# A change to a kernel

A Trainium2 kernel in raw Bass. Each change is traced through the code before it is run; then its result is given, and at the end why.

## The inputs

From the reference program:

~~~python
kernel_name = 'mk_prb_d2_jaxref_r8_6e8930'
~~~

The reference program's inputs, by name, type and shape:

~~~text
L0_attn_x: float32 [4, 512, 128]
L0_attn_wq: float32 [128, 128]
L0_attn_wk: float32 [128, 128]
L0_attn_wv: float32 [128, 128]
L0_attn_wa: float32 [128, 256]
L0_attn_wg: float32 [128, 128]
L0_attn_wo: float32 [128, 128]
L0_attn_rms_scale: float32 [128]
L0_ffn_wqkv: float32 [24, 128]
L0_ffn_w1: float32 [8, 704, 128]
L0_ffn_w2: float32 [8, 128, 352]
L1_attn_A_log: float32 [128, 16]
L1_attn_B_mat: float32 [128, 16]
L1_attn_C_mat: float32 [128, 16]
L1_attn_D_vec: float32 [128]
L1_attn_W_dt: float32 [128, 128]
L1_attn_b_dt: float32 [128]
L1_ffn_router_w: float32 [128, 64]
L1_ffn_router_b: float32 [64]
L1_ffn_w1: float32 [64, 128, 32]
L1_ffn_b1: float32 [64, 32]
L1_ffn_w2: float32 [64, 32, 128]
L1_ffn_b2: float32 [64, 128]
L1_ffn_sw1: float32 [2, 128, 256]
L1_ffn_sb1: float32 [2, 256]
L1_ffn_sw2: float32 [2, 256, 128]
L1_ffn_sb2: float32 [2, 128]
~~~

## The kernel

This version passes the check below. Parts that the changes do not touch are left out, as marked.

~~~python
import math
from contextlib import ExitStack
import concourse.bass as bass
from concourse import mybir
ALU = mybir.AluOpType
ACT = mybir.ActivationFunctionType
AX = mybir.AxisListType.X
F32 = mybir.dt.float32
F32R = mybir.dt.float32r
BF16 = mybir.dt.bfloat16
P = 128
TB = 512
# ... lines 13 to 16 left out
class Chain:
    def __init__(self, eng, sem, at=0):
        self.eng, self.sem, self.base, self.n = eng, sem, at, 0
    def __call__(self, ins):
        ins.then_inc(self.sem, 1)
        self.n += 1
        self.wait()
    def wait(self):
        self.eng.wait_ge(self.sem, self.base + self.n)
def program(nc, x, wq, wk, wv, wa, wg, wo, rms_scale, wqkv, w1, w2, A_log, B_mat, C_mat, D_vec, W_dt, b_dt,
            router_w, router_b, rw1, rb1, rw2, rb2, sw1, sb1, sw2, sb2, out):
    NB, T, D = x.shape
    NTOK = NB * T
    NT = NTOK // P
    TPB = TB // P
    E0, F2, _ = w1.shape
    F = F2 // 2
    FT = [(s, min(P, F - s)) for s in range(0, F, P)]
    NF = len(FT)
# ... lines 36 to 43 left out
    NTILE = NTOK * TOPK // P + E0 - 1
# ... lines 45 to 47 left out
    assert D == P and T == TB and NS == NG and E0 == 2 * NB and NF == 3
# ... lines 49 to 52 left out
    normed = nc.dram_tensor("normed", (NTOK, D), F32).ap()
    parts = nc.dram_tensor("parts", (NTOK * TOPK + NTILE * P, D), F32).ap()
    with ExitStack() as ctx:
# ... lines 56 to 61 left out
        ones = sb("ones", [P, TB])
# ... lines 63 to 78 left out
        def here():
            return (nc.sbuf_base + 31) // 32 * 32
        def over(base, limit):
            offset = base
            def place(name, shape, dt=F32):
                nonlocal offset
                t = nc.alloc_sbuf_tensor_at(name, shape, dt, offset=offset)
                offset += (math.prod(shape[1:]) * 4 + 31) // 32 * 32
                assert offset <= limit, (name, offset, limit)
                return t
            return place
        res = sb("res", [P, NT, P])
        base = here()
        xn_tok = sb("xn_tok", [P, NT, P])
        held = over(base, nc.sbuf_base)
        kept = [held(f"kept_{n}", [P, TB]) for n in range(4)]
        base = here()
        xr_tok = sb("xr_tok", [P, NT, P])
        qkv_t = over(base, nc.sbuf_base)("qkv_t", [3 * E0, NTOK])
        loaded = over(base, nc.sbuf_base)
        x_tile = [loaded(f"x_tile_{r}", [P, D]) for r in range(XRING)]
        base = here()
        xn_hi = sb("xn_hi", [P, NTOK], F32R)
        xn_lo = sb("xn_lo", [P, NTOK], F32R)
        in_tiles = over(base, nc.sbuf_base)
        xt_hi = [in_tiles(f"xt_hi_{r}", [P, P], F32R) for r in range(TRING)]
        xt_lo = [in_tiles(f"xt_lo_{r}", [P, P], F32R) for r in range(TRING)]
        t_sil = [in_tiles(f"t_sil_{r}", [P, F]) for r in range(2)]
        t_hid = [in_tiles(f"t_hid_{r}", [P, NF * P]) for r in range(TRING)]
        t_hid_t = [in_tiles(f"t_hid_t_{r}", [P, NF * P]) for r in range(2)]
        t_out = [in_tiles(f"t_out_{r}", [P, P]) for r in range(ORING)]
        slot_hot = over(base, nc.sbuf_base)("slot_hot", [P, NSEL, P])
        base = here()
        xr_hi = sb("xr_hi", [P, NTOK], F32R)
        xr_lo = sb("xr_lo", [P, NTOK], F32R)
        both = over(base, nc.sbuf_base)("both", [P, NT, TOPK, P])
        turning = over(base, nc.sbuf_base)
        turn_k = [turning(f"turn_k_{r}", [P, TB]) for r in range(2)]
        turn_th = [turning(f"turn_th_{r}", [P, TB]) for r in range(2)]
        turn_sin, turn_cos, turn_two = (turning(f"turn_{n}", [P, TB]) for n in ("sin", "cos", "two"))
        theta_mask = turning("theta_mask", [P, TB])
        stats = sb("stats", [P, NT, 6])
        mv = sb("mv", [P, NT, 2])
        nrm = sb("nrm", [P, 6, NT])
        qkv = sb("qkv", [P, NT, 3 * E0])
        base = here()
        pair = sb("pair", [P, NT, E0 * E0])
        held = over(base, nc.sbuf_base)
        kept += [held(f"kept_{n}", [P, TB]) for n in range(4, 6)]
        base = here()
        pair2 = sb("pair2", [P, NT, E0 * E0])
        held = over(base, nc.sbuf_base)
        kept += [held(f"kept_{n}", [P, TB]) for n in range(6, 8)]
        proj_raw = over(base, nc.sbuf_base)("proj_raw", [P, 6, P])
# ... lines 133 to 143 left out
        slot, slot_n, slot_p, slot_w = (sb(f"slot_{n}", [P, TOPK, NT]) for n in ("at", "n", "p", "w"))
        per_e = sb("per_e", [P, 5, E0])
        per_t = sb("per_t", [P, 4, NT])
        counts = sb("counts", [1, 2, NTILE])
        above = sb("above", [1, NTILE, E0])
        tile_e = sb("tile_e", [1, NTILE], mybir.dt.int32)
        base = here()
        at_all = sb("at_all", [P, 12, TB])
        at = {n: at_all[:, i, :] for i, n in enumerate((
# ... lines 153 to 163 stand in the diff
        sw1_lo = shared("sw1_lo", [P, ES, HS], F32R)
        sw2_sb = shared("sw2_sb", [P, NSH, P])
        sel = nc.alloc_sbuf_tensor_at("sel", [P, NG * P], BF16, offset=base + 4 * TB * 4)
        base = here()
        w_hi = sb("w_hi", [P, E0, F2], F32R)
        w_lo = sb("w_lo", [P, E0, F2], F32R)
        w_out = sb("w_out", [P, E0, NF, P])
        later = over(base, nc.sbuf_base)
        DECS = 3
        dec = [later(f"dec_{j}", [P, NTOK]) for j in range(DECS)]
        state = [later(f"state_{k}", [P, NTOK // 2]) for k in range(4)]
        hid = later("hid", [P, 2, NF, TB])
        sil = later("sil", [P, 2, TB])
        base = here()
        dt_t = sb("dt_t", [P, NTOK])
        win_t = sb("win_t", [P, NTOK])
        cw_b2 = sb("cw_b2", [E1, 2, TB])
        cw_hl = sb("cw_hl", [P, NTOK], F32R)
        first = over(base, nc.sbuf_base)
        rows = first("rows", [P, NT, D])
        proj_hi = first("proj_hi", [P, 6, P], F32R)
        proj_lo = first("proj_lo", [P, 6, P], F32R)
        wo_sb = first("wo_sb", [P, P])
        lower = first("lower", [P, P])
        upto = first("upto", [P, E0, NT])
        place = first("place", [P, E0, NT])
        later_base = base + 16 * 1024
# ... lines 191 to 196 stand in the diff
        u_t = xr_tok[:].rearrange("p a b -> p (a b)")
        y_t = xn_tok[:].rearrange("p a b -> p (a b)")
        sel_now = [sb(f"sel_now_{j}", [P, P], F32R) for j in range(2)]
        g_raw1 = [sb(f"g_raw1_{j}", [P, GE, H1]) for j in range(2)]
        g_hi = [sb(f"g_hi_{j}", [P, P], F32R) for j in range(2)]
        g_lo = [sb(f"g_lo_{j}", [P, P], F32R) for j in range(2)]
        g_w2 = [sb(f"g_w2_{j}", [P, P]) for j in range(2)]
        psum = ctx.enter_context(nc.psum_tensor("psum", [P, 8, TB], F32))
        ps = [psum[:, n, :] for n in range(8)]
        x_in = [sem(f"x_in{b}") for b in range(NB)]
# ... lines 207 to 210 left out
        dve_own, act_own, pool_own = sem("dve_own"), sem("act_own"), sem("pool_own")
        out_done = sem("out_done")
        consts_ready = sem("consts_ready")
        var_ready, root_ready, rms_ready = sem("var_ready"), sem("root_ready"), sem("rms_ready")
        tok_ready = sem("tok_ready")
        small_turned, small_hi, small_copied = sem("small_turned"), sem("small_hi"), sem("small_copied")
        weights_split = sem("weights_split")
        turned, hi_ready, lo_ready = sem("turned"), sem("hi_ready"), sem("lo_ready")
        qkv_t_made, qkv_t_copied = sem("qkv_t_made"), sem("qkv_t_copied")
        qkv_made, qkv_copied = sem("qkv_made"), sem("qkv_copied")
        r0_arg, r0_exp = sem("r0_arg"), sem("r0_exp")
        e_turned, e_copied, e_taken = sem("e_turned"), sem("e_copied"), sem("e_taken")
# ... lines 223 to 230 left out
        both_in = [sem(f"both_in{b}") for b in range(NB)]
        fr_pe, fr_act, fr_dve = sem("fr_pe"), sem("fr_act"), sem("fr_dve")
# ... lines 233 to 248 left out
        def blk(buf, b):
            return buf[:, b * TB:(b + 1) * TB]
        act_passed, pool_passed = sem("act_passed"), sem("pool_passed")
        NBLK = NB
        STEPS = 24
        BLOCKS = range(NB)
        def counted(steps, ops):
            table, total = {}, 0
            for name, b in steps:
# ... lines 258 to 272 stand in the diff
        FR_BESIDE = {-2: [("sign", 0), ("sign", 1)], -1: [("turn", 0)], 0: [("turn", 1)], 3: [("tan_a", 2)], 4: [("tan_b", 2)],
# ... lines 274 to 281 stand in the diff
        BACK_AT = (0, 9, 19, 28)
        BACK_STEPS = {"whole": 0, "rest": 1, "wrap": 2, "sin": 3, "double": 4, "spin": 5, "fall_i": 6, "fall_r": 7,
                      "sum": 8, "wo": 9, "add": 10}
        BACK_OPS = {"whole": 1, "rest": 1, "wrap": 3, "spin": 2, "fall_i": 2, "fall_r": 2, "sum": 3, "add": 1}
        def beside(n, names):
            return [(name, b) for b, first in enumerate(BACK_AT) for name in names if first + BACK_STEPS[name] == n]
        BK_DVE = counted([what for n in range(NTILE + 3) for what in beside(n, BACK_OPS)], BACK_OPS)
        BACK_ACT = {"sin": 3, "double": 2}
        BK_ACT = counted([what for n in range(NTILE + 3) for what in beside(n, BACK_ACT)], BACK_ACT)
# ... lines 291 to 297 left out
        HALF = NTOK // 2
        SCANS = 2 * GPI
        softplus_bufs = [[at[n] for n in names] for names in (
            ("s0", "s1", "q"), ("m2", "decay", "mag"), ("k", "kv", "ar"), ("ai", "neg", "sq"))]
# ... lines 302 to 304 left out
        def _(sp):
            def load_expert(e, j):
                for half in range(2):
                    r0 = half * F
                    sp.dma_start(e_raw1[j][:, half * NF:half * NF + 2, :],
                                 w1[e, r0:r0 + 2 * P, :].rearrange("... (c p) d -> ... p c d", p=P)
                                 ).then_inc(e_in[j], 16)
                    sp.dma_start(e_raw1[j][0:FT[2][1], half * NF + 2, :],
                                 w1[e, r0 + 2 * P:r0 + F, :]).then_inc(e_in[j], 16)
                sp.dma_start(e_raw2[j][:, :], w2[e, :, :]).then_inc(e_in[j], 16)
# ... lines 315 to 323 left out
            for b in range(NB):
# ... lines 325 to 342 left out
            for e in range(2, E0):
                sp.wait_ge(e_turned, 2 * (e - 2) + 2)
                load_expert(e, e % 2)
                if e == 3:
                    sp.wait_ge(tok_ready, NT)
                    sp.dma_start(normed.rearrange("(c p) d -> p c d", p=P), rows[:, :, :]).then_inc(normed_out, 16)
# ... lines 349 to 355 left out
            sp.wait_ge(fr_dve, max(FR_DVE.values()))
# ... lines 357 to 361 left out
            parts_v = parts[NTILE * P:NTILE * P + NTOK * TOPK, :].rearrange("(c p k) d -> p c (k d)", p=P, k=TOPK)
            for b in range(NB):
# ... lines 364 to 372 left out
            for b in range(NB):
# ... lines 374 to 376 left out
            sp.wait_ge(out_done, 16 * NB)
        @block.gpsimd
        def _(pool):
            own = Chain(pool, pool_own)
            own(pool.memset(ident[:, :], 0.0))
            own(pool.affine_select(out=ident[:, :], in_=ident[:, :], compare_op=ALU.not_equal, fill=1.0,
                                   base=0, pattern=[[-1, P]], channel_multiplier=1))
# ... lines 384 to 387 left out
            own(pool.memset(w_out[:, :, NF - 1, :], 0.0))
            pool.nop().then_inc(consts_ready, 1)
            own(pool.memset(lower[:, :], 1.0))
            own(pool.affine_select(out=lower[:, :], in_=lower[:, :], compare_op=ALU.is_gt, fill=0.0,
                                   base=0, pattern=[[1, P]], channel_multiplier=-1))
            own(pool.iota(numbers[:, 0:NTILE], [[P, NTILE]], base=0, channel_multiplier=1))
            own(pool.tensor_copy(spare[:, :], numbers[:, 0:NTILE]))
            own(pool.iota(numbers[:, :], [[1, P]], base=0, channel_multiplier=0))
            own(pool.tensor_copy(lane[:, :], numbers[:, :]))
            for k in range(TOPK):
                own(pool.iota(numbers[:, 0:NT], [[P * TOPK, NT]], base=NTILE * P + k, channel_multiplier=TOPK))
                own(pool.tensor_copy(part_no[:, k, :], numbers[:, 0:NT]))
            pool.nop().then_inc(consts_ready, 1)
            def split(src, hi, lo):
                own(pool.tensor_scalar(hi, src, 1.0, 0.0, ALU.mult, ALU.add))
                own(pool.tensor_tensor(lo, src, hi.bitcast(F32), ALU.subtract))
            pool.wait_ge(proj_in, 16 * 6)
# ... lines 405 to 410 stand in the diff
            pool.nop().then_inc(pads_ready, 1)
            def fetch(n):
                if n >= XRING:
                    pool.wait_ge(x_turned, n - XRING + 1)
                pool.indirect_dma_start(
                    out=x_tile[n % XRING][:, :], out_offset=None, in_=normed,
                    in_offset=bass.IndirectOffsetOnAxis(ap=token[:, n:n + 1], axis=0)).then_inc(x_tile_in[n % XRING], 16)
            pool.wait_ge(normed_out, 16)
# ... lines 419 to 426 left out
            def prepare(n):
# ... lines 428 to 432 left out
                if n == 29:
                    split(sw1_raw[:, :, :], sw1_hi[:, :, :], sw1_lo[:, :, :])
                    pool.nop().then_inc(weights_split, 1)
                if n == 31:
                    own(pool.memset(sel[:, :], 0.0))
                if n in (33, 35):
                    own(pool.affine_select(out=sel_v, in_=sel_v, compare_op=ALU.not_equal, fill=1.0,
                                           base=-E1 * ((n - 33) // 2), pattern=[[-1, E1], [0, H1]],
# ... lines 441 to 454 left out
            for j in range(DECS):
                own(pool.memset(dec[j][:, :].rearrange("p (b t) -> p b t", t=TB)[:, :, 0:1], 0.0))
# ... lines 457 to 490 left out
        def _(act):
            act.wait_ge(var_ready, 1)
            act.activation(nrm[:, 1, :], nrm[:, 0, :], ACT.Sqrt).then_inc(root_ready, 1)
            own = Chain(act, act_own)
            act.wait_ge(small_turned, 1)
            own(act.activation(vec_t[:, :], ps[7][:, 0:N_VEC], ACT.Copy))
            own(act.activation(turn_hi[:, 0, 0:3 * E0], ps[7][:, P:P + 3 * E0], ACT.Copy))
            own(act.activation(turn_hi[:, 1, :], ps[7][:, 2 * P:3 * P], ACT.Copy))
            act.nop().then_inc(small_hi, 1)
            act.wait_ge(var_ready, 2)
            act.activation(nrm[:, 4, :], nrm[:, 3, :], ACT.Sqrt).then_inc(root_ready, 1)
            for b in range(NBLK):
                act.wait_ge(turned, b + 1)
                act.activation(blk(xn_hi, b), ps[b][:, :], ACT.Copy).then_inc(hi_ready, 1)
            def copy_expert(e):
                act.wait_ge(e_turned, 2 * e + 1)
                act.activation(w_hi[:, e, :].rearrange("p (n f) -> p n f", f=F), psum[:, 6:8, 0:F], ACT.Copy
                               ).then_inc(e_copied, 1)
                act.wait_ge(e_turned, 2 * e + 2)
                own(act.activation(w_out[:, e, 0:2, :], ps[5][:, 0:2 * P].rearrange("p (c d) -> p c d", d=P),
                                   ACT.Copy))
                own(act.activation(w_out[0:FT[2][1], e, 2, :], ps[5][0:FT[2][1], 2 * P:3 * P], ACT.Copy))
                act.nop().then_inc(e_copied, 1)
# ... lines 514 to 562 stand in the diff
                step(act.activation(t2[b], ps[FR_BANK["g", b]][:, :], ACT.Silu))
                if b == 0:
                    leave_key(2)
                    leave_key(3)
            for b in LATE:
                step(act.activation(t3[b], held["ar"][b], ACT.Abs))
            def angle(b):
                step = Chain(act, fr_act, FR_ACT["angle", b] - 2)
                act.wait_ge(fr_dve, FR_DVE["tan_b", b])
                step(act.activation(held["decay"][b], held["decay"][b], ACT.Sigmoid))
                step(act.activation(t1[b], t1[b], ACT.Arctan))
            def attention(name, b):
                step = Chain(act, back_act, BK_ACT[name, b] - BACK_ACT[name])
                th, k = turn_th[b % 2][:, :], turn_k[b % 2][:, :]
                if name == "sin":
                    act.wait_ge(back_dve, BK_DVE["wrap", b])
                    step(act.activation(turn_cos[:, :], th, ACT.Abs))
                    step(act.activation(turn_sin[:, :], th, ACT.Sin, scale=math.pi))
                    step(act.activation(k, turn_cos[:, :], ACT.Sin, scale=-math.pi, bias=half_pi[:, 0:1]))
                else:
                    step(act.activation(th, turn_sin[:, :], ACT.Square))
                    step(act.activation(turn_cos[:, :], th, ACT.Copy, scale=-2.0, bias=1.0))
            def copy_x(n):
# ... lines 586 to 588 left out
                act.activation(xt_hi[n % TRING][:, :], ps[X_BANK][:, 0:P], ACT.Copy).then_inc(x_hi_ready, 1)
            def tile_silu(n):
# ... lines 591 to 593 left out
                act.activation(t_sil[n % 2][:, :], ps[H0_BANKS[n % 2][0]][:, 0:F], ACT.Silu).then_inc(sil_ready, 1)
            def copy_hidden(n):
# ... lines 596 to 598 left out
                act.activation(t_hid_t[n % 2][:, :], ps[H_BANK][:, 0:NF * P], ACT.Copy).then_inc(h_copied, 1)
            act.wait_ge(table_ready, 1)
            def weigh_out(n):
# ... lines 602 to 604 left out
                act.activation(t_out[n % ORING][:, :], ps[O_BANK][:, 0:P], ACT.Copy,
                               scale=weight[:, n:n + 1]).then_inc(o_out, 1)
# ... lines 607 to 623 left out
            own(act.activation(ssm_a[:, :], ssm_raw[:, 0, :], ACT.Exp))
            own(act.activation(ssm_a[:, :], ssm_a[:, :], ACT.Copy, scale=-1.0))
            act.activation(warm[:, 0:1], half_pi[:, :], ACT.Sqrt)
            act.wait_ge(var_ready, 3)
            act.activation(nrm[:, 1, :], nrm[:, 0, :], ACT.Sqrt).then_inc(root_ready, 1)
            act.activation(warm[:, 1:2], half_pi[:, :], ACT.Exp)
            for b in range(NBLK):
                act.wait_ge(turned, 2 * NBLK + b + 1)
                own(act.activation(blk(u_t, b), ps[b][:, :], ACT.Copy))
                act.activation(blk(xn_hi, b), blk(u_t, b), ACT.Copy).then_inc(hi_ready, 1)
            for b in range(NBLK):
                act.wait_ge(dt_made, b + 1)
                own(act.activation(blk(dt_t, b), ps[4 + b][:, :], ACT.Identity, bias=vec_t[:, V_BDT:V_BDT + 1]))
                act.nop().then_inc(dt_left, 1)
            def copy_cw(b):
                act.wait_ge(cw_turned, b + 1)
                act.activation(blk(cw_hl, b), ps[b % 2][:, :], ACT.Copy)
                if b >= 2:
                    act.wait_ge(b2_used, b - 1)
                act.activation(cw_b2[:, b % 2, :], ps[b % 2][0:E1, :], ACT.Copy).then_inc(cw_copied, 1)
            def decay(n):
                if n >= DECS:
                    act.wait_ge(scanned, 2 * (n - DECS) + 2)
                act.activation(dec[n % DECS][:, :].rearrange("p (b t) -> p b t", t=TB)[:, :, 1:TB],
                               dt_t[:, :].rearrange("p (b t) -> p b t", t=TB)[:, :, 1:TB], ACT.Exp,
                               scale=ssm_a[:, n:n + 1]).then_inc(decay_ready, 1)
            for c in range(NSH * NBLK):
                k, tb = divmod(c, NBLK)
                if c in range(NBLK):
                    own(act.activation(softplus_bufs[c][0][:, :], blk(dt_t, c), ACT.Abs))
                if c == AHEAD_OF_CW:
                    act.wait_ge(r1_arg, 1)
                    act.activation(pair[:, :, :], pair[:, :, :], ACT.Exp).then_inc(r1_exp, 1)
                    for b in range(NBLK):
                        e = softplus_bufs[b][0]
                        own(act.activation(e[:, :], e[:, :], ACT.Exp, scale=-1.0))
# ... lines 660 to 671 left out
            def silu(c):
# ... lines 673 to 677 left out
            for i in range(NG // GPI):
                for c in range(i * GSTEPS, (i + 1) * GSTEPS):
                    silu(c)
                    if c == 1:
                        act.wait_ge(win_ready, NBLK)
                        for n in range(GPI):
                            decay(n)
                if i < NG // GPI - 1:
                    for j in range(GPI):
                        decay((i + 1) * GPI + j)
        @block.vector
        def _(dve):
            own = Chain(dve, dve_own)
            def norm_stats(layer, done=0):
# ... lines 692 to 701 left out
                own(dve.tensor_scalar(nrm[:, 0, :], mv[:, :, 1], LN_EPS, None, ALU.add))
# ... lines 703 to 705 left out
            own(dve.reciprocal(nrm[:, 2, :], nrm[:, 1, :]))
            own(dve.tensor_tensor(nrm[:, 3, :], mv[:, :, 1], nrm[:, 2, :], ALU.mult))
            own(dve.tensor_tensor(nrm[:, 3, :], nrm[:, 3, :], nrm[:, 2, :], ALU.mult))
            own(dve.tensor_scalar(nrm[:, 3, :], nrm[:, 3, :], RMS_EPS, None, ALU.add))
            dve.nop().then_inc(var_ready, 1)
            for t in range(NT):
                dve.tensor_scalar(rows[:, t, :], res[:, t, :], mv[:, t, 0:1], nrm[:, 2, t:t + 1],
                                  ALU.subtract, ALU.mult).then_inc(tok_ready, 1)
# ... lines 714 to 721 left out
            for b in range(NBLK):
                dve.wait_ge(hi_ready, b + 1)
                dve.tensor_tensor(blk(xn_lo, b), ps[b][:, :], blk(xn_hi, b).bitcast(F32), ALU.subtract
                                  ).then_inc(lo_ready, 1)
# ... lines 726 to 732 left out
            pr = pair[:, :, :].rearrange("p t (e j) -> p t e j", j=E0)
# ... lines 734 to 739 left out
            dve.nop().then_inc(r0_arg, 1)
            dve.wait_ge(root_ready, 2)
            own(dve.reciprocal(nrm[:, 5, :], nrm[:, 4, :]))
            dve.nop().then_inc(rms_ready, 1)
            dve.wait_ge(r0_exp, 1)
# ... lines 745 to 755 left out
            dve.nop().then_inc(r0_arg, 1)
# ... lines 757 to 763 left out
            dve.wait_ge(r0_exp, 2)
# ... lines 765 to 768 left out
            for b in range(NBLK):
                dve.wait_ge(hi_ready, NBLK + b + 1)
                dve.scalar_tensor_tensor(blk(xr_lo, b), ps[1 + b][:, :], vec_t[:, V_RMS:V_RMS + 1],
                                         blk(xr_hi, b).bitcast(F32), ALU.mult, ALU.subtract).then_inc(lo_ready, 1)
# ... lines 773 to 824 left out
            step = Chain(dve, fr_dve)
            half = [slice(0, TB // 2), slice(TB // 2, TB)]
            def key_value(b):
                dve.wait_ge(fr_pe, FR_PE["v", b])
                dve.wait_ge(fr_act, FR_ACT["k", b])
                step(dve.tensor_tensor(held["kv"][b], ps[FR_BANK["v", b]][:, :], held["kv"][b], ALU.mult))
            def square(b):
                dve.wait_ge(fr_act, FR_ACT["ai", b])
                step(dve.tensor_tensor(t1[b], t1[b], held["decay"][b], ALU.add))
                step(dve.tensor_scalar(t1[b], t1[b], 2.0 ** -110, 2.0 ** 117, ALU.max, ALU.min))
            def turn_part(name, b):
                step = Chain(dve, fr_dve, FR_DVE[name, b] - FR_OPS[name])
                den = t3[b] if b in LATE else held["q"][b]
                if name == "tan_a":
                    dve.wait_ge(fr_act, max(FR_ACT["sqrt", b], FR_ACT["abs", b]))
                    step(dve.tensor_tensor(den, den, held["decay"][b], ALU.add))
                    step(dve.reciprocal(t1[b][:, half[0]], den[:, half[0]]))
                if name == "tan_b":
                    step(dve.reciprocal(t1[b][:, half[1]], den[:, half[1]]))
                    step(dve.tensor_tensor(t1[b], held["ai"][b], t1[b], ALU.mult))
                if name == "sign":
                    step(dve.tensor_scalar(t2[b], held["ar"][b], 0.0, -2.0, ALU.is_lt, ALU.mult))
                    step(dve.tensor_scalar(t3[b], t2[b], 1.0, 1.0 / math.pi, ALU.add, ALU.mult))
                if name == "turn":
                    dve.wait_ge(fr_act, FR_ACT["angle", b])
                    step(dve.tensor_tensor(t1[b], t1[b], t3[b], ALU.mult))
# ... lines 851 to 858 stand in the diff
            turn_part("tan_b", 0)
            dve.wait_ge(table_made, 1)
            slot_part, slot_weight = (ps[1][:, n * NTILE:(n + 1) * NTILE] for n in range(2))
            own(dve.tensor_tensor(part[:, :], slot_part, spare[:, :], ALU.max))
            own(dve.tensor_scalar(token_f[:, :], slot_part, -float(NTILE * P), 0.0, ALU.add, ALU.max))
            own(dve.tensor_scalar(token_f[:, :], token_f[:, :], 0.5, -0.25, ALU.mult, ALU.add))
# ... lines 865 to 870 stand in the diff
            key_value(2)
            key_value(3)
            for b in BLOCKS:
                dve.wait_ge(fr_pe, FR_PE["q", b])
                dve.wait_ge(fr_act, FR_ACT["silu", b])
                step(dve.tensor_tensor(held["q"][b], ps[FR_BANK["q", b]][:, :], t2[b], ALU.mult))
            def attention(name, b):
                step = Chain(dve, back_dve, BK_DVE[name, b] - BACK_OPS[name])
                th, k = turn_th[b % 2][:, :], turn_k[b % 2][:, :]
                kv, q, ar, ai, decay = (held[n][b] for n in ("kv", "q", "ar", "ai", "decay"))
                sin, cos, two = turn_sin[:, :], turn_cos[:, :], turn_two[:, :]
                if name == "whole":
                    step(dve.tensor_tensor_scan(k, ones[:, :], ar, 0.0, ALU.mult, ALU.add))
                if name == "rest":
                    step(dve.tensor_tensor_scan(th, ones[:, :], ai, 0.0, ALU.mult, ALU.add))
                if name == "wrap":
                    step(dve.tensor_scalar(ar, k, ROUND_INT, ROUND_INT, ALU.add, ALU.subtract))
                    step(dve.tensor_tensor(k, k, ar, ALU.subtract))
                    step(dve.tensor_tensor(th, k, th, ALU.add))
                if name == "spin":
                    dve.wait_ge(back_act, BK_ACT["double", b])
                    step(dve.scalar_tensor_tensor(two, sin, 2.0, k, ALU.mult, ALU.mult))
                    step(dve.tensor_tensor(k, kv, cos, ALU.mult))
                if name == "fall_i":
                    step(dve.tensor_tensor(sin, kv, two, ALU.mult))
                    step(dve.tensor_tensor_scan(ai, decay, sin, 0.0, ALU.mult, ALU.add))
                if name == "fall_r":
                    step(dve.tensor_tensor_scan(ar, decay, k, 0.0, ALU.mult, ALU.add))
                    step(dve.tensor_tensor(ar, ar, cos, ALU.mult))
                if name == "sum":
                    step(dve.tensor_tensor(ai, ai, two, ALU.mult))
                    step(dve.tensor_tensor(ar, ar, ai, ALU.add))
                    step(dve.tensor_tensor(kv, ar, q, ALU.mult))
# ... lines 904 to 911 left out
            def gate(n):
# ... lines 913 to 915 left out
                dve.tensor_tensor(t_hid[n % TRING][:, 0:F], t_sil[n % 2][:, :], ps[H0_BANKS[n % 2][1]][:, 0:F],
# ... lines 917 to 943 left out
            own(dve.reciprocal(nrm[:, 2, :], nrm[:, 1, :]))
            for t in range(NT):
                dve.tensor_scalar(xn_tok[:, t, :], res[:, t, :], mv[:, t, 0:1], nrm[:, 2, t:t + 1],
                                  ALU.subtract, ALU.mult).then_inc(tok_ready, 1)
            for b in range(NBLK):
                dve.wait_ge(hi_ready, 2 * NBLK + b + 1)
                dve.tensor_tensor(blk(xn_lo, b), blk(u_t, b), blk(xn_hi, b).bitcast(F32), ALU.subtract
                                  ).then_inc(lo_ready, 1)
# ... lines 952 to 970 left out
            own(dve.tensor_tensor(pair[:, :, :], logits, top[:, :, 0:1].to_broadcast([P, NT, E1]), ALU.subtract))
            dve.nop().then_inc(r1_arg, 1)
            dve.wait_ge(r1_exp, 1)
            own(dve.tensor_tensor(pair[:, :, :], pair[:, :, :], pair2[:, :, :], ALU.mult))
            own(dve.tensor_reduce(rrow[:, 0, :], pair[:, :, :], AX, ALU.add))
            own(dve.reciprocal(rrow[:, 1, :], rrow[:, 0, :]))
            dve.wait_ge(turned, 3 * NBLK)
            for n in range(2):
                own(dve.tensor_tensor(xn_tok[:, :, n * E1:(n + 1) * E1], pair[:, :, :],
                                      rrow[:, 1, :, None].to_broadcast([P, NT, E1]), ALU.mult))
            dve.nop().then_inc(cw_ready, 1)
            def split_cw(b):
                dve.wait_ge(cw_copied, b + 1)
                low = cw_hl[E1:P, b * TB:(b + 1) * TB]
                own(dve.tensor_tensor(low, ps[b % 2][E1:P, :], low.bitcast(F32), ALU.subtract))
                dve.nop().then_inc(cw_split, 1)
            def softplus(b):
# ... lines 988 to 994 left out
                own(dve.scalar_tensor_tensor(blk(dt_t, b), blk(dt_t, b), 0.0, l[:, :], ALU.max, ALU.add))
                own(dve.tensor_tensor(blk(win_t, b), blk(dt_t, b), blk(u_t, b), ALU.mult))
# ... lines 997 to 1037 left out
            for b in range(NBLK):
                own(dve.scalar_tensor_tensor(blk(y_t, b), ps[4 + b][:, :], sb2_sum[:, 0:1], blk(y_t, b),
# ... lines 1040 to 1046 left out
        def _(pe):
            pe.wait_ge(consts_ready, 1)
            pe.wait_ge(turn_in, 16 * 8)
            pe.transpose(ps[7][:, 0:N_VEC], vec_raw[:, :], ident[0:N_VEC, 0:N_VEC])
            pe.transpose(ps[7][:, P:P + 3 * E0], turn_raw[0:3 * E0, 0, :], ident[0:3 * E0, 0:3 * E0])
            pe.transpose(ps[7][:, 2 * P:3 * P], turn_raw[:, 1, :], ident[:, :]).then_inc(small_turned, 1)
            def turn_tiles(src, bank, first):
                for t in range(NT):
                    pe.wait_ge(tok_ready, first + t + 1)
                    ins = pe.transpose(ps[bank + t // TPB][:, (t % TPB) * P:(t % TPB + 1) * P], src[:, t, 0:D], ident[:, :])
# ... lines 1057 to 1063 stand in the diff
                    pe.wait_ge(e_copied, 3 * e)
                for half in range(2):
                    for n, (f0, m) in enumerate(FT):
                        ins = pe.matmul(ps[6 + half][:, f0:f0 + m], e_raw1[j][0:m, half * NF + n, :],
                                        ident[0:m, 0:m], start=n == 0, stop=n == NF - 1, skip_group_check=True)
                ins.then_inc(e_turned, 1)
# ... lines 1070 to 1082 stand in the diff
                product(pe, ps[b][0:3 * E0, :], turn_hi[:, 0, 0:3 * E0], turn_lo[:, 0, 0:3 * E0],
                        blk(xn_hi, b), blk(xn_lo, b)).then_inc(qkv_t_made, 1)
            for t in range(NT):
                pe.wait_ge(qkv_t_copied, t // TPB + 1)
# ... lines 1087 to 1103 stand in the diff
                if bank in held_by:
                    other = held_by[bank]
                    if other[0] == "v":
                        pe.wait_ge(fr_dve, FR_DVE["kv", other[1]])
                    elif other[0] == "q":
                        pe.wait_ge(fr_dve, FR_DVE["q", other[1]])
                    elif other[0] == "g":
# ... lines 1111 to 1122 stand in the diff
                    ins = pe.matmul(ps[ATT_BANK][:, n * P:(n + 1) * P], held["kv"][b][:, n * P:(n + 1) * P],
                                    wo_sb[:, :], start=True, stop=True)
                ins.then_inc(back_pe, 1)
            def expert_of(n):
                return bass.ds(pe.value_load(tile_e[0:1, n:n + 1], min_val=0, max_val=E0 - 1), 1)
            def turn_x(n):
                pe.wait_ge(x_tile_in[n % XRING], 16 * (n // XRING + 1))
                if n >= 1:
                    pe.wait_ge(x_lo_ready, n)
                pe.transpose(ps[X_BANK][:, 0:P], x_tile[n % XRING][:, 0:D], ident[:, :]).then_inc(x_turned, 1)
            def hidden(n):
# ... lines 1134 to 1137 left out
                half = [slice(0, F), slice(F, F2)]
                acc = [ps[b][:, 0:F] for b in H0_BANKS[n % 2]]
# ... lines 1140 to 1149 left out
            def turn_hidden(n):
# ... lines 1151 to 1153 left out
                for c in range(NF):
                    ins = pe.transpose(ps[H_BANK][:, c * P:(c + 1) * P], t_hid[n % TRING][:, c * P:(c + 1) * P],
                                       ident[:, :])
                ins.then_inc(h_turned, 1)
            def output(n):
                e = expert_of(n)
                pe.wait_ge(h_copied, n + 1)
                if n >= 1:
                    pe.wait_ge(o_out, n)
                for c in range(NF):
                    ins = pe.matmul(ps[O_BANK][:, 0:P], t_hid_t[n % 2][:, c * P:(c + 1) * P],
# ... lines 1165 to 1182 stand in the diff
            pe.wait_ge(fr_act, FR_ACT["silu", NB - 1])
            pe.wait_ge(pads_ready, 1)
            for n in range(-2, NTILE + 3):
                if n + 2 < NTILE:
                    turn_x(n + 2)
                if 0 <= n < NTILE:
                    hidden(n)
                if 0 <= n - 2 < NTILE:
                    turn_hidden(n - 2)
# ... lines 1192 to 1195 left out
            turn_tiles(xn_tok, 0, 2 * NT)
            pe.wait_ge(weights_split, 2)
            pe.wait_ge(late_in, 16 * 8)
            for b in range(NBLK):
                pe.wait_ge(hi_ready, 2 * NBLK + b + 1)
                pe.wait_ge(lo_ready, 2 * NBLK + b + 1)
                product(pe, ps[b][0:E1, :], rout_hi[:, :], rout_lo[:, :], blk(xn_hi, b), blk(xn_lo, b)
                        ).then_inc(lg_made, 1)
            for b in range(NBLK):
# ... lines 1205 to 1210 left out
                product(pe, ps[4 + b][:, :], turn_hi[:, 1, :], turn_lo[:, 1, :], blk(xn_hi, b), blk(xn_lo, b)
                        ).then_inc(dt_made, 1)
            def shared_in(c):
# ... lines 1214 to 1217 left out
                product(pe, ps[2 + c % 2][:, :], sw1_hi[:, e, n * P:(n + 1) * P], sw1_lo[:, e, n * P:(n + 1) * P],
                        blk(xn_hi, tb), blk(xn_lo, tb)).then_inc(sh_made, 1)
# ... lines 1220 to 1226 left out
            def turn_cw(b):
# ... lines 1228 to 1231 left out
                for n in range(TPB):
                    ins = pe.transpose(ps[b % 2][:, n * P:(n + 1) * P], xn_tok[:, b * TPB + n, :], ident[:, :])
# ... lines 1234 to 1254 left out
            def expert_in(c):
# ... lines 1256 to 1261 left out
                product(pe, ps[c % 2][:, :], g_hi[j][:, :], g_lo[j][:, :], blk(xn_hi, tb), blk(xn_lo, tb)
# ... lines 1263 to 1265 left out
                pe.matmul(ps[2 + c % 2][:, :], sel_now[j][:, :], blk(cw_hl, tb), start=True, stop=True
# ... lines 1267 to 1288 left out
            for b in range(NBLK):
                pe.wait_ge(sum_ready, b + 1)
                for n in range(TPB):
                    ins = pe.transpose(ps[b][:, n * P:(n + 1) * P], y_t[:, b * TB + n * P:b * TB + (n + 1) * P],
# ... lines 1293 to 1315 left out
~~~

## The check

Each version is built for the chip and then run in the instruction-level simulator with its race detector on. The run must end, and the outputs must be finite and agree with the reference within bounds. A version can fail by a data race, a semaphore race, a deadlock, NaN or inf, wrong values, a read of memory that it has not written, or a refusal by the build. The simulator fills memory that was never written with NaN and refuses most reads of bytes that still belong to an earlier tile.

## Change 1, to the kernel above

~~~diff
--- before.py
+++ after.py
@@ -153,11 +153,10 @@
             "k", "kv", "ar", "ai", "sq", "m2", "mag", "decay", "neg", "q", "s0", "s1"))}
         kept = [a[:, :] for a in kept] + list(at.values())
         held = {n: kept[i * NB:(i + 1) * NB] for i, n in enumerate(("kv", "q", "ar", "ai", "decay"))}
-        staged = over(base, nc.sbuf_base)
-        e_raw1 = [staged(f"e_raw1_{j}", [P, 2 * NF, P]) for j in range(2)]
-        e_raw2 = [staged(f"e_raw2_{j}", [P, F]) for j in range(2)]
         base = here()
         for_front = sb("for_front", [P, 6, TB])
+        staged = over(base + 4 * TB * 4, nc.sbuf_base)
+        e_raw2 = [staged(f"e_raw2_{j}", [P, F]) for j in range(2)]
         shared = over(base, nc.sbuf_base)
         sw1_raw = shared("sw1_raw", [P, ES, HS])
         sw1_hi = shared("sw1_hi", [P, ES, HS], F32R)
@@ -191,6 +190,8 @@
         tile_hot = nc.alloc_sbuf_tensor_at("tile_hot", [P, NSEL, 2, NTILE], F32, offset=later_base)
         front_2 = nc.alloc_sbuf_tensor_at("front_2", [P, 6, TB], F32, offset=later_base)
         assert later_base + 6 * TB * 4 <= nc.sbuf_base
+        staged = over(later_base + 3 * TB * 4, nc.sbuf_base)
+        e_raw1 = [staged(f"e_raw1_{j}", [P, 2 * NF, P]) for j in range(2)]
         t1 = [for_front[:, b, :] for b in range(NB)]
         t2 = [for_front[:, NB + b, :] for b in range(2)] + [front_2[:, NB + b, :] for b in range(2)]
         t3 = [front_2[:, b, :] for b in range(NB)]
@@ -258,15 +259,16 @@
                 total += ops[name]
                 table[name, b] = total
             return table
-        PROJ = ([("ar", 0, 2), ("ai", 0, 3), ("ar", 1, 4), ("ai", 1, 5), ("ar", 2, 2), ("ai", 2, 3), ("ar", 3, 4),
-                 ("ai", 3, 5), ("k", 0, 6), ("v", 0, 7), ("k", 1, 2), ("v", 1, 3), ("g", 0, 4), ("q", 0, 5)],
+        PROJ = ([("ar", 0, 1), ("ai", 0, 2), ("ar", 1, 3), ("ai", 1, 4), ("ar", 2, 1), ("ai", 2, 2), ("ar", 3, 3),
+                 ("ai", 3, 4), ("k", 0, 6), ("v", 0, 7), ("k", 1, 2), ("v", 1, 3), ("g", 0, 4), ("q", 0, 5)],
                 [("k", 2, 6), ("v", 2, 7), ("k", 3, 2), ("v", 3, 3), ("g", 1, 4), ("q", 1, 0), ("g", 2, 4), ("q", 2, 1),
                  ("g", 3, 4), ("q", 3, 5)])
         FR_BANK = {(name, b): bank for part_ in PROJ for name, b, bank in part_}
         FR_PE = counted([(name, b) for part_ in PROJ for name, b, _ in part_], {n: 1 for n in ("k", "v", "ar", "ai", "g", "q")})
         LATE = (2, 3)
-        FR_ACT = counted([(name, b) for b in BLOCKS for name in ("ar", "ai")] + [("k", 0), ("k", 1), ("abs", 0), ("abs", 1)]
-                         + [("sqrt", b) for b in BLOCKS] + [("silu", 0), ("k", 2), ("k", 3)]
+        FR_ACT = counted([(name, b) for b in (0, 1, 2) for name in ("ar", "ai")]
+                         + [("abs", 0), ("abs", 1), ("sqrt", 0), ("sqrt", 1), ("ar", 3), ("ai", 3), ("sqrt", 2), ("sqrt", 3)]
+                         + [("k", 0), ("k", 1), ("silu", 0), ("k", 2), ("k", 3)]
                          + [("silu", b) for b in (1, 2, 3)]
                          + [("abs", 2), ("abs", 3)] + [("angle", b) for b in BLOCKS],
                          {"ar": 2, "ai": 2, "k": 1, "abs": 1, "sqrt": 1, "silu": 1, "angle": 2})
@@ -274,8 +276,8 @@
                      9: [("sign", 2)], 12: [("tan_a", 3)], 13: [("tan_b", 3)], 18: [("turn", 2)], 22: [("sign", 3)],
                      23: [("turn", 3)]}
         ANGLES_AT = 14
-        FR_DVE = counted([("kv", 0), ("kv", 1)] + [("m2", b) for b in BLOCKS]
-                         + [(name, b) for b in (0, 1) for name in ("tan_a", "tan_b")] + [("kv", 2), ("kv", 3)]
+        FR_DVE = counted([("m2", b) for b in BLOCKS] + [(name, 0) for name in ("tan_a", "tan_b")] + [("kv", 0), ("kv", 1)]
+                         + [(name, 1) for name in ("tan_a", "tan_b")] + [("kv", 2), ("kv", 3)]
                          + [("q", b) for b in BLOCKS] + [what for n in sorted(FR_BESIDE) for what in FR_BESIDE[n]],
                          {"kv": 1, "m2": 2, "tan_a": 2, "tan_b": 2, "q": 1, "sign": 2, "turn": 4})
         FR_OPS = {"sign": 2, "turn": 4, "tan_a": 2, "tan_b": 2}
@@ -405,6 +407,11 @@
             pool.wait_ge(lo_ready, NBLK)
             split(proj_raw[:, :, :], proj_hi[:, :, :], proj_lo[:, :, :])
             pool.nop().then_inc(weights_split, 1)
+            pool.wait_ge(rms_ready, 1)
+            pool.wait_ge(tok_ready, NT)
+            for t in range(NT):
+                pool.tensor_scalar(xn_tok[:, t, :], rows[:, t, :], nrm[:, 5, t:t + 1], 0.0, ALU.mult, ALU.add
+                                   ).then_inc(tok_ready, 1)
             pool.wait_ge(table_made, 1)
             for r in range(TRING):
                 own(pool.memset(t_hid[r][:, F:NF * P], 0.0))
@@ -514,49 +521,49 @@
                 act.wait_ge(e_taken, e + 1)
                 act.activation(w_lo[:, e, :].rearrange("p (n f) -> p n f", f=F), psum[:, 6:8, 0:F], ACT.Copy
                                ).then_inc(e_copied, 1)
+            for b in range(NBLK):
+                act.wait_ge(qkv_t_made, b + 1)
+                act.activation(blk(qkv_t, b), ps[b][0:3 * E0, :], ACT.Copy).then_inc(qkv_t_copied, 1)
             act.wait_ge(consts_ready, 2)
             copy_expert(0)
-            for b in range(NBLK):
-                act.wait_ge(qkv_t_made, b + 1)
-                act.activation(blk(qkv_t, b), ps[b][0:3 * E0, :], ACT.Copy).then_inc(qkv_t_copied, 1)
+            act.wait_ge(r0_arg, 1)
+            act.activation(pair[:, :, :], pair[:, :, :], ACT.Exp).then_inc(r0_exp, 1)
             copy_expert(1)
             copy_expert(2)
-            act.wait_ge(r0_arg, 1)
-            act.activation(pair[:, :, :], pair[:, :, :], ACT.Exp).then_inc(r0_exp, 1)
-            copy_expert(3)
-            act.wait_ge(rms_ready, 1)
-            act.wait_ge(tok_ready, NT)
-            for t in range(NT):
-                act.activation(xn_tok[:, t, :], rows[:, t, :], ACT.Copy, scale=nrm[:, 5, t:t + 1]
-                               ).then_inc(tok_ready, 1)
             act.wait_ge(r0_arg, 2)
             act.activation(rsm[:, 1, :, :], rsm[:, 1, :, :], ACT.Exp).then_inc(r0_exp, 1)
-            copy_expert(4)
             for b in range(NBLK):
                 act.wait_ge(turned, NBLK + b + 1)
                 act.activation(blk(xr_hi, b), ps[1 + b][:, :], ACT.Identity,
                                scale=vec_t[:, V_RMS:V_RMS + 1]).then_inc(hi_ready, 1)
-            for e in range(5, E0):
-                copy_expert(e)
-            act.wait_ge(e_copied, 3 * E0)
+            copy_expert(3)
             step = Chain(act, fr_act)
-            for b in BLOCKS:
+            def leave_decay(b):
                 act.wait_ge(fr_pe, FR_PE["ar", b])
                 step(act.activation(held["ar"][b], ps[FR_BANK["ar", b]][:, :], ACT.Copy))
                 step(act.activation(held["decay"][b], held["ar"][b], ACT.Square))
                 act.wait_ge(fr_pe, FR_PE["ai", b])
                 step(act.activation(held["ai"][b], ps[FR_BANK["ai", b]][:, :], ACT.Copy))
                 step(act.activation(t1[b], held["ai"][b], ACT.Square))
+            def size(b):
+                act.wait_ge(fr_dve, FR_DVE["m2", b])
+                step(act.activation(held["decay"][b], t1[b], ACT.Sqrt))
             def leave_key(b):
                 act.wait_ge(fr_pe, FR_PE["k", b])
                 step(act.activation(held["kv"][b], ps[FR_BANK["k", b]][:, :], ACT.Copy))
+            for b in (0, 1, 2):
+                copy_expert(4 + b)
+                leave_decay(b)
+            copy_expert(7)
+            for b in (0, 1):
+                step(act.activation(held["q"][b], held["ar"][b], ACT.Abs))
+            size(0)
+            size(1)
+            leave_decay(3)
+            size(2)
+            size(3)
             leave_key(0)
             leave_key(1)
-            for b in (0, 1):
-                step(act.activation(held["q"][b], held["ar"][b], ACT.Abs))
-            for b in BLOCKS:
-                act.wait_ge(fr_dve, FR_DVE["m2", b])
-                step(act.activation(held["decay"][b], t1[b], ACT.Sqrt))
             act.wait_ge(table_made, 1)
             for b in BLOCKS:
                 act.wait_ge(fr_pe, FR_PE["g", b])
@@ -851,8 +858,6 @@
                     step(dve.scalar_tensor_tensor(t1[b], t2[b], -0.25, t1[b], ALU.mult, ALU.add))
                     step(dve.tensor_scalar(held["ar"][b], t1[b], ROUND_TURN, ROUND_TURN, ALU.add, ALU.subtract))
                     step(dve.tensor_tensor(held["ai"][b], t1[b], held["ar"][b], ALU.subtract))
-            key_value(0)
-            key_value(1)
             for b in BLOCKS:
                 square(b)
             turn_part("tan_a", 0)
@@ -865,6 +870,9 @@
             own(dve.tensor_scalar(token[:, :], token_f[:, :], ROUND_INT, ROUND_INT, ALU.add, ALU.subtract))
             own(dve.tensor_copy(weight[:, :], slot_weight))
             dve.nop().then_inc(table_ready, 1)
+            step = Chain(dve, fr_dve, FR_DVE["tan_b", 0])
+            key_value(0)
+            key_value(1)
             turn_part("tan_a", 1)
             turn_part("tan_b", 1)
             step = Chain(dve, fr_dve, FR_DVE["tan_b", 1])
@@ -1057,7 +1065,7 @@
                     if t % TPB == TPB - 1:
                         ins.then_inc(turned, 1)
             turn_tiles(rows, 0, 0)
-            def turn_expert(e):
+            def turn_expert(e, between=()):
                 j = e % 2
                 pe.wait_ge(e_in[j], 80 * (e // 2 + 1))
                 if e > 0:
@@ -1070,13 +1078,14 @@
                 for n, (f0, m) in enumerate(FT):
                     ins = pe.transpose(ps[5][0:m, n * P:(n + 1) * P], e_raw2[j][:, f0:f0 + m], ident[:, :])
                 ins.then_inc(e_turned, 1)
+                for name, b, bank in between:
+                    project(name, b, bank)
                 pe.wait_ge(e_copied, 3 * e + 1)
                 for half in range(2):
                     ins = pe.matmul(ps[6 + half][:, 0:F], minus[:, :], w_hi[:, e, half * F:(half + 1) * F], start=False,
                                     stop=True, skip_group_check=True)
                 ins.then_inc(e_taken, 1)
             pe.wait_ge(small_copied, 1)
-            turn_expert(0)
             for b in range(NBLK):
                 pe.wait_ge(hi_ready, b + 1)
                 pe.wait_ge(lo_ready, b + 1)
@@ -1087,17 +1096,14 @@
                 ins = pe.transpose(ps[0][:, t * 3 * E0:(t + 1) * 3 * E0], qkv_t[:, t * P:(t + 1) * P],
                                    ident[0:3 * E0, 0:3 * E0])
             ins.then_inc(qkv_made, 1)
-            for e in range(1, 5):
+            for e in range(3):
                 turn_expert(e)
             turn_tiles(xn_tok, 1, NT)
-            turn_expert(5)
             pe.wait_ge(chosen_ready, 1)
             pe.wait_ge(consts_ready, 3)
             chosen = rsm[:, 3, :, :].rearrange("p t e -> p (t e)")
             pe.matmul(ps[0][:, 0:P], lower[:, :], chosen, start=True, stop=True)
             pe.matmul(ps[0][:, P:2 * P], ones[:, 0:P], chosen, start=True, stop=True).then_inc(ranked, 1)
-            turn_expert(6)
-            turn_expert(7)
             COLUMN = {"k": 0, "v": 1, "ar": 2, "ai": 3, "g": 4, "q": 5}
             held_by = {}
             def project(name, b, bank):
@@ -1111,12 +1117,18 @@
                         pe.wait_ge(fr_act, FR_ACT["silu", other[1]])
                     else:
                         pe.wait_ge(fr_act, FR_ACT[other])
-                elif bank == 1:
+                if (name, bank) == ("q", 1):
                     pe.wait_ge(table_ready, 1)
                 held_by[bank] = (name, b)
                 n = COLUMN[name]
                 product(pe, ps[bank][:, :], proj_hi[:, n, :], proj_lo[:, n, :], blk(xr_hi, b), blk(xr_lo, b)
                         ).then_inc(fr_pe, 1)
+            turn_expert(3)
+            pe.wait_ge(weights_split, 1)
+            pe.wait_ge(hi_ready, 2 * NBLK)
+            pe.wait_ge(lo_ready, 2 * NBLK)
+            for b in BLOCKS:
+                turn_expert(4 + b, PROJ[0][2 * b:2 * b + 2])
             def attention(b):
                 pe.wait_ge(back_dve, BK_DVE["sum", b])
                 for n in range(TPB):
@@ -1165,18 +1177,14 @@
                                     w_out[:, e, c, :].rearrange("p a d -> p (a d)"),
                                     start=(c == 0), stop=(c == NF - 1))
                 ins.then_inc(o_made, 1)
-            pe.wait_ge(e_copied, 3 * E0)
-            pe.wait_ge(weights_split, 1)
-            pe.wait_ge(hi_ready, 2 * NBLK)
-            pe.wait_ge(lo_ready, 2 * NBLK)
-            for name, b, bank in PROJ[0]:
-                project(name, b, bank)
             pe.wait_ge(hot_ready, 1)
+            pe.wait_ge(fr_act, FR_ACT["ar", 2])
             for c in range(NSEL):
                 ins = pe.matmul(ps[1][:, 0:2 * NTILE], slot_hot[:, c, :], tile_hot[:, c, :, :].rearrange("p a n -> p (a n)"),
                                 start=c == 0, stop=c == NSEL - 1)
             ins.then_inc(table_made, 1)
-            for name, b, bank in PROJ[1]:
+            pe.wait_ge(e_copied, 3 * E0)
+            for name, b, bank in PROJ[0][2 * NB:] + PROJ[1]:
                 project(name, b, bank)
             pe.wait_ge(tile_e_ready, 1)
             pe.wait_ge(fr_dve, FR_DVE["q", NB - 1])
~~~

### Trace

1. Hunks in order.
 - Buffers: `e_raw1` leaves `at_all` for `later_base + 3*TB*4`. `e_raw2` moves to `for_front` at byte 8192.
 - `PROJ`: ar/ai move to banks 1-4. `FR_ACT` and `FR_DVE` are reordered.
 - Pool: a new loop writes `xn_tok` and increments `tok_ready`.
 - ACT: the `qkv_t` copies come before `copy_expert(0)`, the `r0` exponentials move, the `xn_tok` loop goes, and `leave_decay` interleaves with experts 4-7.
 - DVE: `key_value(0)` and `(1)` move after the `table_ready` increment.
 - PE: `turn_expert` gains `between`. Experts 0-2 come before the `xn_tok` transposes, 3-7 after the rank matmuls. The table matmul gains a wait on `fr_act`, and the `e_copied` wait moves after it.

2. Sizes. `LATE = (2, 3)` and the block lists give NB = 4, so E0 = 8. TB = 512 gives NTOK = 2048 and NT = 16. `both` [P, NT, TOPK, P] must fit `xr_hi` plus `xr_lo` (16384 bytes), so TOPK is at most 2, and `calls for both expert ranks` is consistent with 2 through `(k d)` and the factor 0.5 in `token_f`. NTILE = 32 + 7 = 39. `slot_hot` [P, NSEL, P] over 16384 bytes permits NSEL up to 32; covering 4096 selections at 128 per matmul column block requires 32.

3. Correction to step 2: the quoted phrase there is not a code line. TOPK = 2 rests on the `both` bound and on `token_f` being halved to turn a selection number into a token.

4. Space for `e_raw1`. Each is 2·3·128·4 = 3072 bytes, two are 6144. From offset 6144 they end at 12288, which is `later_base + 6*TB*4`, already asserted to fit. `e_raw1[0]` has bytes 6144-9216, `e_raw1[1]` 9216-12288. `first` uses 8192+3072+3072+512·4 = 16384, so `rows` through `place` stay below `later_base`.

5. Who else lives there? `front_2` slots 3, 4, 5 are `t3[3]`, `t2[2]`, `t2[3]`. Those are written by silu and the sign, abs or `tan_a` steps, after g projections, which follow `pe.wait_ge(e_copied, 3 * E0)` on PE. They close. Beside `cw_hl`, which is written much later, the other occupant is `tile_hot`, [P, 32, 2, 39] F32 at `later_base`: 32·2·39·4 = 9984 bytes. It covers all of `e_raw1[0]` and 768 bytes of `e_raw1[1]`. Before the change `e_raw1` was in `at_all`, with no overlap.

6. Who writes `tile_hot`, and when? ACT is printed whole between its start and the `table_made` wait, and has no such write. Pool reaches `pool.wait_ge(table_made, 1)` without one. The table matmul reads it after `hot_ready`. So the writer is DVE in the omitted lines 773-824, following the rank results.

7. When is `e_raw1` live? SP loads expert e at `sp.wait_ge(e_turned, 2 * (e - 2) + 2)`: expert 7 arrives after expert 5 is turned. PE now issues `ranked`, then expert 3, then waits `lo_ready` 2·NBLK, then runs experts 4, 5, 6, 7. DVE increments that `lo_ready` just before lines 773-824. So at the moment DVE can begin building the hot tables, PE has experts 4-7 still to read and SP has loads of 6 and 7 to write. Does anything order the `tile_hot` writes after those? `hot_ready` orders only PE's table matmul after DVE. In the printed code no DVE wait on `e_turned` or `e_copied` appears. The deciding lines are left out, but they are unchanged, and their buffer previously had no tie to expert staging. The finding is a DVE write against DMA write and PE read of the same bytes.

8. `e_raw2`: bytes 8192 upward in `for_front` are `t2[0]`, `t2[1]`; `t1` is bytes 0-8191. ACT's early Square into `t1` misses it. `t2` silu follows the `e_copied` wait. Closed.

9. Banks. `turn_tiles(xn_tok, 1, NT)` fills 1-4, read by ACT and DVE; PE waits `hi_ready` and `lo_ready` 2·NBLK before the first projection. Experts keep 5, 6, 7. `ar 2` in bank 1 waits `FR_ACT["ar", 0]` through `held_by`. The table in bank 1 waits `FR_ACT["ar", 2]`; `q 2` waits `table_ready`. Closed.

10. Deadlock trial. Expert 4: PE raises `e_turned` to 10, projects ar0/ai0, waits `e_copied` 13; ACT's `copy_expert(4)` supplies it, then gets `e_taken` 5. Expert 6's projections need `leave_decay(0)`, which follows copy 4. Expert 7's need `leave_decay(1)`, which follows copy 5. `size(0)` needs `m2` 0, which needs only `ai` 0. `square(3)` needs `leave_decay(3)`, after sizes 0 and 1. No cycle.

11. Counts. ACT issues ar/ai 0-2, abs 0-1, sqrt 0-1, ar/ai 3, sqrt 2-3, k 0-1, as the table says. DVE: m2 eight, tan_0 four, then `step` restarts at `FR_DVE["tan_b", 0]` for kv. They agree.

12. Pool's `xn_tok` loop reads `rows` and `nrm[:, 5]` after `tok_ready` NT and `rms_ready`; all SBUF, so the Trainium skill's ban on GpSimd in PSUM is not touched. DVE's 16 increments precede Pool's by the wait, so `tok_ready` thresholds stay unambiguous. `project` is defined before its first call from `turn_expert`.

13. Forecast: the counts, banks and waits close, but the new `e_raw1` place shares 3840 bytes with `tile_hot`, whose DVE writes have no printed order against staging experts 4-7. The skill's overview states that engines run independently and are ordered only by semaphores. A data race is expected first; the remaining doubt is an unseen DVE wait on the experts.

Verdict before the run: it fails with a data race (chance of passing: 24 in 100).

### Result

The version failed with a data race.

~~~text
RaceCondition: Single-core race (core 0)
WRITE(tile_hot_121) without proper synchronization with prior op READ(e_raw1_0_123) which is PE instruction #110, but this WRITE is only synchronized with PE instructions through #98.
Prior Instruction I-3576 :  PE Matmult wait:S[e_copied]>=12 out=[dt.float32@psum_set+3072:[[4096, 128], [1, 128]]] in=[dt.float32@ident_set:[[128, 128], [1, 128]], dt.float32@e_raw1_0_123_set:[[768, 128], [1, 128]]] start_tensor_calc=True stop_tensor_calc=False tile_size=(128, 128) tile_position=(0, 0) 
Current Instruction I-2301 : DVE TensorTensor wait:S[dve_own]>=115 out=[dt.float32@tile_hot_121_set:[[2496, 128], [78, 32], [1, 39]]] in=[dt.float32@lane_set:[[128, 128], [0, 32], [1, 39]], dt.float32@slot_n_set:[[32, 128], [1, 32], [0, 39]]] op=AluOpType.is_equal  update:S[dve_own]++1
~~~

## Trying a fix

Step 7 found this: DVE writes `tile_hot`, synchronized through PE #98, the second rank matmul, while expert 4's first matmul, PE #110, reads `e_raw1_0`. Separate bytes are needed; moving `tile_hot` over `xn_tok` and the start of `xr_tok` preserves the new staging and projection order.

~~~diff
--- before.py
+++ after.py
@@ -90,4 +90,5 @@
         res = sb("res", [P, NT, P])
         base = here()
+        hot_base = base
         xn_tok = sb("xn_tok", [P, NT, P])
         held = over(base, nc.sbuf_base)
@@ -188,5 +189,5 @@
         place = first("place", [P, E0, NT])
         later_base = base + 16 * 1024
-        tile_hot = nc.alloc_sbuf_tensor_at("tile_hot", [P, NSEL, 2, NTILE], F32, offset=later_base)
+        tile_hot = nc.alloc_sbuf_tensor_at("tile_hot", [P, NSEL, 2, NTILE], F32, offset=hot_base)
         front_2 = nc.alloc_sbuf_tensor_at("front_2", [P, 6, TB], F32, offset=later_base)
         assert later_base + 6 * TB * 4 <= nc.sbuf_base
~~~

The 9984 bytes fit the adjacent 16384. Rank matmuls follow the `xn_tok` and `qkv_t` reads. The table matmul precedes the key projections whose results reach `kv`, and token fetches likely follow `table_ready`. No wait or count changes, so no new deadlock arises. An unseen use of `xn_tok` or `xr_tok`, or another race hidden by this one, remains the risk; the printed lifetimes favour passing. Chance of passing: 71 in 100.

The patched version passed the check.

The offsets show that `tile_hot` and `e_raw1` no longer share bytes, and the run shows that no check failed at the new place; it was not run on a chip. The patch cures the fault and gives up no overlap: no wait or instruction moves. That fetches into `x_tile` follow `table_ready` was a guess at left-out lines, marked "likely". The order that `tile_hot` needs is printed: Pool runs `pool.wait_ge(table_made, 1)` before any fetch, and the last table matmul raises `table_made`. The try's "Separate bytes are needed" is too strict: a DVE wait for the last expert's `e_turned` before the `tile_hot` writes would also order them, but it would give up their overlap with the experts.

## Why change 1 failed

The deciding rule, from the Trainium skill's architecture overview: engines run in parallel and only semaphores order them. Once two tensors share bytes, a write of the shared bytes through one must be ordered against the reads and writes of those bytes through the other, directly or through a chain of waits or drains; here the `tile_hot` writes had no such order after the remaining expert loads and reads. In the earlier passing kernel `e_raw1` lay under `at_all`, apart from `tile_hot`, so no such wait was needed. A chip would be exposed too: the write could replace expert 4's raw weights before they are transposed (not run).

The trace in hindsight. The forecast was right. Steps 4, 5 and 7 decided it.

Step 7 is incomplete: "SP has loads of 6 and 7 to write". Expert 5's load waits for `e_turned` 8, which `turn_expert(3)` itself raises, so loads 5, 6 and 7 can all still be outstanding when `ranked` completes, and nothing waits for loads 3 and 4 to land before then either. Its "experts 4-7 still to read" also leaves out expert 3, which PE turns after `ranked` from `e_raw1_1`, whose first 768 bytes lie under `tile_hot`.

Step 2's quoted phrase was no code line, as step 3 already corrected.

Steps 6 and 7 rested on left-out DVE lines. The message settles both: DVE writes `tile_hot`, with no sufficient wait on PE. Its [78, 32] and [1, 39] pattern also confirms NSEL = 32 and 39 tiles, which step 2 had inferred.

To carry over. When a buffer moves onto another buffer's bytes, or the uses of two buffers that share bytes move, name the loads, writes and reads of both and check that a chain of waits or drains puts the last use of one before the first write of the other.
